# A change to a kernel

A Trainium2 kernel in raw Bass. Each change is traced through the code before it is run; then its result is given, and at the end why.

## The inputs

The reference program's inputs, by name, type and shape:

~~~text
dense_ctx: float32 [512, 16]
ids: int32 [512, 39]
tbl_0: float32 [1250, 16]
tbl_1: float32 [1000, 16]
tbl_2: float32 [125000, 16]
tbl_3: float32 [1250, 16]
tbl_4: float32 [1250, 16]
tbl_5: float32 [125000, 16]
tbl_6: float32 [125000, 16]
tbl_7: float32 [125000, 16]
tbl_8: float32 [125000, 16]
tbl_9: float32 [1250, 16]
tbl_10: float32 [1250, 16]
tbl_11: float32 [12500, 16]
tbl_12: float32 [12500, 16]
tbl_13: float32 [1000, 16]
tbl_14: float32 [1000, 16]
tbl_15: float32 [12500, 16]
tbl_16: float32 [1250, 16]
tbl_17: float32 [1250, 16]
tbl_18: float32 [12500, 16]
tbl_19: float32 [12500, 16]
tbl_20: float32 [12500, 16]
tbl_21: float32 [1250, 16]
tbl_22: float32 [12500, 16]
tbl_23: float32 [125000, 16]
tbl_24: float32 [125000, 16]
tbl_25: float32 [1250, 16]
tbl_26: float32 [125000, 16]
tbl_27: float32 [1250, 16]
tbl_28: float32 [12500, 16]
tbl_29: float32 [1000, 16]
tbl_30: float32 [125000, 16]
tbl_31: float32 [125000, 16]
tbl_32: float32 [12500, 16]
tbl_33: float32 [1000, 16]
tbl_34: float32 [125000, 16]
tbl_35: float32 [1000, 16]
tbl_36: float32 [1250, 16]
tbl_37: float32 [1250, 16]
tbl_38: float32 [12500, 16]
W_top1: float32 [272, 512]
b_top1: float32 [512]
W_top2: float32 [512, 256]
b_top2: float32 [256]
W_top3: float32 [256, 1]
L0_rec_w0: float32 [39, 39, 128]
L0_rec_w1: float32 [39, 64, 128]
L0_rec_w2: float32 [39, 64, 128]
L0_rec_b0: float32 [128]
L0_rec_b1: float32 [128]
L0_rec_b2: float32 [128]
~~~

## The kernel

This version passes the check below.

~~~python
import numpy as np
import concourse.bass as bass
from concourse import mybir
from contextlib import ExitStack
B, F, D = 512, 39, 16
SIZES = [1250, 1000, 125000, 1250, 1250, 125000, 125000, 125000, 125000, 1250, 1250, 12500, 12500,
         1000, 1000, 12500, 1250, 1250, 12500, 12500, 12500, 1250, 12500, 125000, 125000, 1250,
         125000, 1250, 12500, 1000, 125000, 125000, 12500, 1000, 125000, 1000, 1250, 1250, 12500]
S, HALF = 128, 64
BC = 32
N = BC * D
C = B // BC
GP, GB = 128, 10
FULL, PART = 120, 6
assert FULL * GB + (GP - FULL) * PART == F * BC and PART <= GB
T1 = -(-F // 2)
COPIES = 3
ROWS = COPIES * F
assert HALF - 1 + 2 * T1 - 1 < ROWS
T0 = 7
ANCHORS = [(0, F, 0), (F, 16, 25), (55, 9, 41), (HALF, 16, 6), (80, 3, 22), (83, 45, 32)]
def field_of(p, t):
    return (p % HALF + p // HALF * T1 + t) % F
def anchor_of(p):
    first, _, row = next(a for a in reversed(ANCHORS) if a[0] <= p)
    return (row + p - first) % F
def pairs_of_layer0():
    found = {}
    for t in range(T0):
        for p in range(S):
            pair = frozenset((anchor_of(p), field_of(p, t)))
            found.setdefault(pair, (p, t))
    assert len(found) == F * (F + 1) // 2
    return found
PARTS = [(0, 4), (4, 8), (8, 14), (14, T1)]
FIRST_PARTS = [(0, 2), (2, 4), (4, T0), (T0, 10), (10, 14), (14, 17), (17, T1)]
def part_of(t):
    return next(q for q, (first, end) in enumerate(PARTS) if first <= t < end)
DENSE = 16
H1, H2 = 512, 256
WHOLE, LOW_DVE, LOW_POOL = "whole", "low part by VectorE", "low part by GpSimd"
STACKED = "whole, its second tile split and stacked"
LETTER = {"w": WHOLE, "d": LOW_DVE, "p": LOW_POOL, "h": STACKED}
KINDS = {1: "pwppwpwddh", 0: "dwww", 2: "wdwpwpwpwh"}
def groups_of(layer, tiles, partitions):
    found, t = [], 0
    for letter in KINDS[layer]:
        n = min(2, tiles - t)
        found.append((layer, t, n, partitions[t:t + n], LETTER[letter]))
        t += n
    assert t == tiles
    return found
L1_GROUPS = groups_of(1, T1, [S] * (T1 - 1) + [HALF])
L0_GROUPS = groups_of(0, T0, [S] * T0)
L2_GROUPS = groups_of(2, T1, [S] * (T1 - 1) + [HALF])
BODY = L1_GROUPS + L0_GROUPS + L2_GROUPS
N1, N0 = len(L1_GROUPS), len(L0_GROUPS)
LAYER0 = range(N1, N1 + N0)
SPLIT = [i for i, g in enumerate(BODY) if g[4] in (LOW_DVE, LOW_POOL)]
STACKS = [i for i, g in enumerate(BODY) if g[4] == STACKED]
RING = 8
PART_RING = 3
TURN = -(-len(BODY) // RING) * RING
PART_TURN = -(-len(SPLIT) // PART_RING) * PART_RING
WHOLES = [i for i, g in enumerate(BODY) if g[4] in (WHOLE, STACKED)]
WEIGHT_ORDER = [*LAYER0, *range(N1), *range(N1 + N0, len(BODY))]
PAIRED = [0,2]
assert all(i % 2 == 0 and BODY[i][:1] == BODY[i + 1][:1] and BODY[i][3] == BODY[i + 1][3] for i in PAIRED)
LOW_LAG = 2
LATE = (LOW_DVE, STACKED)
COUNTED = {
    "all": lambda g: True,
    "split": lambda g: g[4] in (LOW_DVE, LOW_POOL),
    "stacked": lambda g: g[4] == STACKED,
    LOW_DVE: lambda g: g[4] == LOW_DVE,
    LOW_POOL: lambda g: g[4] == LOW_POOL,
}
def count(what, c, index):
    counts = COUNTED[what]
    in_layer0 = sum(counts(BODY[i]) for i in LAYER0)
    here = sum(counts(g) for g in BODY[:index + 1])
    if isinstance(c, int) and c == -1:
        return here - sum(counts(g) for g in L1_GROUPS)
    if isinstance(c, int) and c == C - 1 and index >= N1 + N0:
        here -= in_layer0
    return c * sum(counts(g) for g in BODY) + (in_layer0 + here)
def before_in_slot(c, position, ring, turn, members):
    back = 0
    while True:
        position -= ring
        if position < 0:
            position, back = position + turn, back + 1
        if position >= len(members):
            continue
        index = members[position]
        if isinstance(c, int):
            if c - back < -1:
                return None
            if c - back == -1 and index not in LAYER0:
                continue
            if c - back == C - 1 and index in LAYER0:
                continue
        return c - back, index
def dlrm_cin_kernel(nc, ids, base, tables, dense, w0a, w0b, b0, bx0, w1, b1, bx1, w2, b2,
                    wt1, bt1, wt2, bt2, wt3, out):
    fp32, fp32r, i32 = mybir.dt.float32, mybir.dt.float32r, mybir.dt.int32
    ALU, ACT, AX = mybir.AluOpType, mybir.ActivationFunctionType, mybir.AxisListType
    RELU = ACT.Relu
    ctx = ExitStack()
    with ctx:
        def sb(name, shape, dt=fp32):
            return ctx.enter_context(nc.sbuf_tensor(name, shape, dt))
        def bank(name):
            return ctx.enter_context(nc.psum_tensor(name, [128, N], fp32))
        def sem(name):
            return ctx.enter_context(nc.semaphore(name))
        x0_rows = nc.dram_tensor("x0_rows", [C, ROWS, N], fp32, kind="Internal")
        ids_sb = sb("ids_sb", [GP, C * GB], i32)
        base_sb = sb("base_sb", [GP, GB], i32)
        rows_sb = sb("rows_sb", [GP, C * GB], i32)
        gathered = sb("gathered", [GP, 2, GB * D])
        x0_same = sb("x0_same", [128, 2, N])
        x0_rep = sb("x0_rep", [128, 2 * T1, N])
        products = sb("products", [128, RING, 2, N])
        high = sb("high", [128, PART_RING, 2, N], fp32r)
        low = sb("low", [128, PART_RING, 2, N], fp32r)
        stacks = sb("stacks", [128, len(STACKS), N], fp32r)
        w_whole = sb("w_whole", [128, len(WHOLES), 2, S])
        w_stack_high = sb("w_stack_high", [128, len(STACKS), S], fp32r)
        w_stack_low = sb("w_stack_low", [S, len(STACKS), S], fp32r)
        w_high = sb("w_high", [128, len(SPLIT), 2, S], fp32r)
        w_low = sb("w_low", [128, len(SPLIT), 2, S], fp32r)
        b0_sb, bx0_sb = sb("b0_sb", [128, 1]), sb("bx0_sb", [128, 1])
        b1_sb, bx1_sb = sb("b1_sb", [128, 1]), sb("bx1_sb", [128, 1])
        b2_sb = sb("b2_sb", [128, 1])
        direct01 = sb("direct01", [128, N])
        direct2 = sb("direct2", [128, N])
        logit01 = sb("logit01", [128, B])
        logit2 = sb("logit2", [128, B])
        bt1_sb = sb("bt1_sb", [128, H1 // 128])
        bt2_sb = sb("bt2_sb", [128, H2 // 128])
        def staged(first, p, tiles):
            flat = x0_rep[0:p, T1:2 * T1, :].rearrange("p t n -> p (t n)")
            return flat[:, first * S:(first + tiles) * S].rearrange("p (t s) -> p t s", s=S)
        w0a_sb, w0b_sb, w0_sb = staged(0, S, T0), staged(T0, S, T0), staged(2 * T0, S, T0)
        w1_sb, w2_sb = staged(3 * T0, 128, T1), staged(3 * T0 + T1, 128, T1)
        w_sb = [w0_sb, w1_sb, w2_sb]
        wt1_sb = x0_rep[:, 0:2, 0:H1]
        wt1d_sb = x0_rep[0:DENSE, 2, 0:H1]
        dense_sb = x0_rep[0:DENSE, 3, 0:B]
        wt2_sb = x0_rep[:, 4:8, 0:H2]
        wt3_sb = x0_rep[:, 8, 0:H2 // 128]
        early_dense = products[0:DENSE, RING - 1, 0, :]
        early_wt1d = products[0:DENSE, RING - 1, 1, :]
        assert all(i % RING != RING - 1 for i in LAYER0)
        hidden1 = products[:, 0:2, :, :].rearrange("p a b n -> p (a b) n")
        hidden2 = products[:, 2, :, :]
        y_sb = products[0:1, 3, 0, :]
        z = [bank("z0"), bank("z1"), bank("z2")]
        xk = [bank("xk0"), bank("xk1")]
        spare = [bank("spare0"), bank("spare1"), bank("spare2")]
        EARLY = len(spare)
        z_hidden1 = [spare[0], spare[1], spare[2], z[0]]
        z_hidden2 = [z[1], xk[0]]
        z_y = xk[1]
        ids_loaded = sem("ids_loaded")
        rows_made = sem("rows_made")
        gather_done = [sem("gather_done0"), sem("gather_done1")]
        x0_written = sem("x0_written")
        w0_loaded = sem("w0_loaded")
        w0_added = sem("w0_added")
        w1_loaded = sem("w1_loaded")
        w2_loaded = sem("w2_loaded")
        w_rounded = sem("w_rounded")
        w_copied = sem("w_copied")
        biases_loaded = sem("biases_loaded")
        early_loaded = sem("early_loaded")
        top_loaded = sem("top_loaded")
        same_loaded = sem("same_loaded")
        first_loaded = [sem(f"first_loaded{q}") for q in range(len(FIRST_PARTS))]
        rep_loaded = [sem(f"rep_loaded{q}") for q in range(len(PARTS))]
        made = sem("made")
        rounded = sem("rounded")
        low_by = {LOW_DVE: sem("low_by_dve"), LOW_POOL: sem("low_by_pool")}
        stack_rounded, stack_low = sem("stack_rounded"), sem("stack_low")
        w_stack_rounded, w_stack_made = sem("w_stack_rounded"), sem("w_stack_made")
        used = sem("used")
        xk0_ready, xk1_ready = sem("xk0_ready"), sem("xk1_ready")
        direct0_ready, direct1_ready = sem("direct0_ready"), sem("direct1_ready")
        direct2_ready = sem("direct2_ready")
        logit01_ready, logit2_ready = sem("logit01_ready"), sem("logit2_ready")
        hidden1_done, hidden1_ready = sem("hidden1_done"), sem("hidden1_ready")
        hidden2_done, hidden2_ready = sem("hidden2_done"), sem("hidden2_ready")
        y_done, y_ready = sem("y_done"), sem("y_ready")
        stored = sem("stored")
        def write_x0(engine, c):
            engine.wait_ge(gather_done[c % 2], 16 * GB * (c // 2 + 1))
            for first, n, entries in ((0, FULL, GB), (FULL, GP - FULL, PART)):
                row = first * GB * D // N
                dst = x0_rows[bass.ds(c, 1), row:row + 1, :]
                dst = bass.AP(dst.tensor, dst.offset + first * GB * D % N,
                              [[entries * D, n], [F * N, COPIES], [1, entries * D]])
                src = gathered[first:first + n, c % 2, 0:entries * D]
                engine.dma_start(dst, src.unsqueeze(1).broadcast_to([n, COPIES, entries * D])) \
                    .then_inc(x0_written, 16)
        def load_same(engine, c, runs=ANCHORS):
            for p, n, row in runs:
                src = x0_rows[bass.ds(c, 1), row:row + 1, 0:N]
                src = bass.AP(src.tensor, src.offset, [[N, n], [1, N]])
                engine.dma_start(x0_same[p:p + n, c % 2, :], src).then_inc(same_loaded, 16)
        def load_replicated(engine, c, e, part, loaded):
            first, end = part
            src = x0_rows[bass.ds(c, 1), T1 * e + first:T1 * e + first + 1, :]
            src = bass.AP(src.tensor, src.offset, [[N, HALF], [1, (end - first) * N]])
            dst = x0_rep[e * HALF:(e + 1) * HALF, c % 2 * T1 + first:c % 2 * T1 + end, :]
            engine.dma_start(dst.rearrange("p t n -> p (t n)"), src).then_inc(loaded, 16)
        def part_slot(index):
            return SPLIT.index(index) % PART_RING
        def wait_slot(engine, c, index):
            before = before_in_slot(c, index, RING, TURN, range(len(BODY)))
            if before:
                kind = BODY[before[1]][4]
                if kind in low_by:
                    engine.wait_ge(low_by[kind], count(kind, *before))
                else:
                    engine.wait_ge(used, count("all", *before))
        def wait_part_slot(engine, c, index):
            before = before_in_slot(c, SPLIT.index(index), PART_RING, PART_TURN, SPLIT)
            if before:
                engine.wait_ge(used, count("all", *before))
        def low_part(engine, ops, c, index):
            _, _, n, (p, *_), kind = BODY[index]
            wait_part_slot(engine, c, index)
            engine.wait_ge(rounded, count("split", c, index))
            slot = part_slot(index)
            ops.tensor_tensor(low[0:p, slot, 0:n, :], products[0:p, index % RING, 0:n, :],
                              high[0:p, slot, 0:n, :].bitcast(fp32), ALU.subtract).then_inc(low_by[kind], 1)
        block = ctx.enter_context(nc.Block())
        WRITES = 2
        HELD = 5
        @block.sync
        def _(sp):
            sp.dma_start(ids_sb[:, :], ids).then_inc(ids_loaded, 16)
            sp.dma_start(w0a_sb, w0a).then_inc(w0_loaded, 16)
            sp.dma_start(w0b_sb, w0b).then_inc(w0_loaded, 16)
            write_x0(sp, 0)
            sp.wait_ge(x0_written, 16 * WRITES)
            load_same(sp, 0, ANCHORS[0::2])
            load_replicated(sp, 0, 0, FIRST_PARTS[0], first_loaded[0])
            for q in range(1, len(FIRST_PARTS)):
                if q == HELD:
                    sp.wait_ge(first_loaded[q - 2], 32)
                for e in range(2):
                    load_replicated(sp, 0, e, FIRST_PARTS[q], first_loaded[q])
            sp.wait_ge(x0_written, 16 * WRITES * 2)
            sp.wait_ge(same_loaded, 16 * len(ANCHORS))
            load_same(sp, 1)
            sp.wait_ge(w_copied, len(BODY))
            sp.wait_ge(w_stack_made, len(STACKS))
            for q, part in enumerate(PARTS):
                for e in range(2):
                    load_replicated(sp, 1, e, part, rep_loaded[q])
            sp.wait_ge(made, count("all", -1, N1 + N0 - 1))
            for c in range(2, C):
                write_x0(sp, c)
                sp.wait_ge(x0_written, 16 * WRITES * (c + 1))
                sp.wait_ge(same_loaded, 16 * len(ANCHORS) * c)
                load_same(sp, c)
                for q, part in enumerate(PARTS):
                    sp.wait_ge(rep_loaded[q], 32 * (c - 1))
                    sp.wait_ge(made, count("all", c - 2, N1 + N0 + (part[1] - 1) // 2))
                    for e in range(2):
                        load_replicated(sp, c, e, part, rep_loaded[q])
            sp.wait_ge(made, count("all", C - 2, len(BODY) - 1))
            sp.dma_start(dense_sb, dense).then_inc(top_loaded, 16)
            sp.dma_start(wt1_sb, wt1[0:256, :].rearrange("(t p) m -> p t m", p=128)).then_inc(top_loaded, 16)
            sp.dma_start(wt1d_sb, wt1[256:256 + DENSE, :]).then_inc(top_loaded, 16)
            sp.dma_start(wt2_sb, wt2.rearrange("(t p) m -> p t m", p=128)).then_inc(top_loaded, 16)
            sp.dma_start(wt3_sb, wt3).then_inc(top_loaded, 16)
            sp.wait_ge(y_ready, 1)
            sp.dma_start(out.rearrange("b a -> a b"), y_sb).then_inc(stored, 16)
            sp.wait_ge(stored, 16)
        @block.gpsimd
        def _(pool):
            def gather(c):
                if c >= 2:
                    pool.wait_ge(x0_written, 16 * WRITES * (c - 1))
                for j in range(GB):
                    row = rows_sb[:, c * GB + j:c * GB + j + 1]
                    pool.indirect_dma_start(out=gathered[:, c % 2, j * D:(j + 1) * D], out_offset=None, in_=tables,
                                            in_offset=bass.IndirectOffsetOnAxis(ap=row, axis=0)) \
                        .then_inc(gather_done[c % 2], 16)
            def body(c):
                for index in range(len(BODY)):
                    if index == N1 and c + 2 < C:
                        gather(c + 2)
                    if BODY[index][4] == LOW_POOL and not (c == C - 1 and index in LAYER0):
                        low_part(pool, nc.gpsimd, c, index)
            pool.wait_ge(ids_loaded, 32)
            nc.gpsimd.tensor_tensor(rows_sb[:, :].rearrange("p (c j) -> p c j", j=GB),
                                    ids_sb[:, :].rearrange("p (c j) -> p c j", j=GB),
                                    base_sb[:, :].unsqueeze(1).broadcast_to([GP, C, GB]),
                                    ALU.add).then_inc(rows_made, 1)
            pool.wait_ge(rows_made, 1)
            gather(0)
            gather(1)
            for index in LAYER0:
                if BODY[index][4] == LOW_POOL:
                    low_part(pool, nc.gpsimd, -1, index)
            for c in range(C):
                body(c)
        @block.vector
        def _(dve):
            def paired(c, index):
                return index in PAIRED and not (isinstance(c, int) and c == 0)
            def multiply(c, index):
                layer, t, n, (p, *_), _ = BODY[index]
                pair = paired(c, index)
                slots = products[0:p, index % RING, 0:n, :]
                if pair:
                    n += BODY[index + 1][2]
                    slots = products[0:p, index % RING:index % RING + 2, :, :].rearrange("p a b n -> p (a b) n")
                if layer == 0:
                    half = (c + 1) % 2
                    row = x0_same[0:p, bass.ds(half, 1), :].rearrange("p a n -> p (a n)")
                else:
                    half = c % 2
                    row = xk[layer - 1][0:p, :]
                rep = x0_rep[0:p, bass.ds(half * T1 + t, n), 0:N]
                nc.vector.tensor_tensor(slots, rep, row.unsqueeze(1).broadcast_to([p, n, N]),
                                        ALU.mult).then_inc(made, 1 + pair)
            def logits01(c):
                dve.wait_ge(direct1_ready, c + 1)
                nc.vector.tensor_reduce(logit01[:, bass.ds(c * BC, BC)],
                                        direct01[:, :].rearrange("s (b d) -> s b d", d=D),
                                        axis=AX.X, op=ALU.add).then_inc(logit01_ready, 1)
            def logits2(c):
                dve.wait_ge(direct2_ready, c + 1)
                nc.vector.tensor_reduce(logit2[:, bass.ds(c * BC, BC)],
                                        direct2[:, :].rearrange("s (b d) -> s b d", d=D),
                                        axis=AX.X, op=ALU.add).then_inc(logit2_ready, 1)
            def make_low(c, index):
                index %= len(BODY)
                if index in STACKS:
                    dve.wait_ge(stack_rounded, count("stacked", c, index))
                    at = STACKS.index(index)
                    nc.vector.tensor_tensor(stacks[HALF:128, at, :], products[0:HALF, index % RING, 1, :],
                                            stacks[0:HALF, at, :].bitcast(fp32), ALU.subtract).then_inc(stack_low, 1)
                else:
                    low_part(dve, nc.vector, c, index)
            def wait_first(t, tiles):
                for part, loaded in zip(FIRST_PARTS, first_loaded):
                    if t <= part[0] < t + tiles:
                        dve.wait_ge(loaded, 32)
            def body(c, indices):
                late = []
                if not (isinstance(c, int) and c < 1):
                    late = [(c - 1, i - len(BODY)) for i in range(len(BODY) - LOW_LAG, len(BODY))
                            if BODY[i][4] in LATE]
                for index in indices:
                    layer, t, n, _, kind = BODY[index]
                    if layer == 1:
                        if t == 0:
                            dve.wait_ge(xk0_ready, c + 1)
                        if isinstance(c, int) and c == 0:
                            wait_first(t, n + 2 * (index in PAIRED))
                        elif t == PARTS[part_of(t)][0]:
                            dve.wait_ge(rep_loaded[part_of(t)], 32 * c)
                    if layer == 0:
                        if t == 0:
                            dve.wait_ge(same_loaded, 16 * len(ANCHORS) * (c + 2))
                        if isinstance(c, int) and c == -1:
                            wait_first(t, n)
                        elif t == PARTS[part_of(t)][0]:
                            dve.wait_ge(rep_loaded[part_of(t)], 32 * (c + 1))
                    if layer == 2 and t == 0:
                        while late:
                            make_low(*late.pop(0))
                        dve.wait_ge(xk1_ready, c + 1)
                    if not paired(c, index - 1):
                        wait_slot(dve, c, index)
                        if paired(c, index):
                            wait_slot(dve, c, index + 1)
                        multiply(c, index)
                    if kind in LATE:
                        late.append((c, index))
                    while late and late[0][1] <= index - LOW_LAG:
                        make_low(*late.pop(0))
                    if index == 8 and not (isinstance(c, int) and c == 0):
                        logits2(c - 1)
                    if index == N1 + N0 + 4:
                        logits01(c)
                if isinstance(c, int) and c in (-1, C - 1):
                    while late:
                        make_low(*late.pop(0))
            everything = range(len(BODY))
            dve.wait_ge(w0_loaded, 32)
            nc.vector.tensor_tensor(w0_sb, w0a_sb, w0b_sb, ALU.add).then_inc(w0_added, 1)
            dve.wait_ge(w0_added, 1)
            for n_taken, index in enumerate(WEIGHT_ORDER):
                layer, t, n, (p, *_), kind = BODY[index]
                if index == 0:
                    dve.wait_ge(gather_done[0], 16 * GB)
                    dve.wait_ge(w1_loaded, 16)
                if index == N1 + N0:
                    dve.wait_ge(w2_loaded, 16)
                if index in WHOLES:
                    nc.vector.tensor_copy(w_whole[0:p, WHOLES.index(index), 0:n, :],
                                          w_sb[layer][0:p, t:t + n, :]).then_inc(w_copied, 1)
                else:
                    at = SPLIT.index(index)
                    dve.wait_ge(w_rounded, sum(i in SPLIT for i in WEIGHT_ORDER[:n_taken + 1]))
                    nc.vector.tensor_tensor(w_low[0:p, at, 0:n, :], w_sb[layer][0:p, t:t + n, :],
                                            w_high[0:p, at, 0:n, :].bitcast(fp32),
                                            ALU.subtract).then_inc(w_copied, 1)
            for at, index in enumerate(STACKS):
                layer, t = BODY[index][:2]
                dve.wait_ge(w_stack_rounded, at + 1)
                nc.vector.tensor_tensor(w_stack_low[:, at, :], w_sb[layer][:, t + 1, :],
                                        w_stack_high[:, at, :].bitcast(fp32), ALU.subtract) \
                    .then_inc(w_stack_made, 1)
            body(-1, LAYER0)
            body(0, everything)
            with dve.Fori(1, C - 1) as c:
                body(c, everything)
            body(C - 1, [i for i in everything if i not in LAYER0])
            logits2(C - 1)
        @block.tensor
        def _(pe):
            tiles = [T0, T1, T1]
            def contract(c, index):
                layer, t, n, partitions, kind = BODY[index]
                slot, out = index % RING, z[layer][:, :]
                if kind == STACKED:
                    at, stack = WHOLES.index(index), STACKS.index(index)
                    pe.wait_ge(made, count("all", c, index))
                    nc.tensor.matmul(out, w_whole[:, at, 0, :], products[:, slot, 0, :], start=False, stop=False)
                    pe.wait_ge(stack_low, count("stacked", c, index))
                    nc.tensor.matmul(out, w_stack_high[:, stack, :], stacks[:, stack, :], start=False, stop=False)
                    mm = nc.tensor.matmul(out, w_stack_low[:, stack, :], stacks[:, stack, :],
                                          start=False, stop=True)
                elif kind == WHOLE:
                    at = WHOLES.index(index)
                    pe.wait_ge(made, count("all", c, index))
                    for i, p in enumerate(partitions):
                        mm = nc.tensor.matmul(out, w_whole[0:p, at, i, :], products[0:p, slot, i, :],
                                              start=(t + i == 0), stop=(t + i == tiles[layer] - 1))
                else:
                    at, part = SPLIT.index(index), part_slot(index)
                    pe.wait_ge(rounded, count("split", c, index))
                    for i, p in enumerate(partitions):
                        nc.tensor.matmul(out, w_high[0:p, at, i, :], high[0:p, part, i, :],
                                         start=(t + i == 0), stop=False)
                        nc.tensor.matmul(out, w_low[0:p, at, i, :], high[0:p, part, i, :], start=False, stop=False)
                    pe.wait_ge(low_by[kind], count(kind, c, index))
                    for i, p in enumerate(partitions):
                        mm = nc.tensor.matmul(out, w_high[0:p, at, i, :], low[0:p, part, i, :],
                                              start=False, stop=(t + i == tiles[layer] - 1))
                mm.then_inc(used, 1)
            def body(c, indices):
                first = isinstance(c, int) and c == 0
                for index in indices:
                    layer, t = BODY[index][:2]
                    if t == 0 and layer == 0 and not (isinstance(c, int) and c < 0):
                        pe.wait_ge(direct0_ready, c + 1)
                    if t == 0 and layer == 1 and not first:
                        pe.wait_ge(direct1_ready, c)
                    if t == 0 and layer == 2 and not first:
                        pe.wait_ge(direct2_ready, c)
                    contract(c, index)
            everything = range(len(BODY))
            pe.wait_ge(early_loaded, 32)
            pe.wait_ge(x0_written, 16 * WRITES)
            for m in range(EARLY):
                nc.tensor.matmul(z_hidden1[m][:, :], early_wt1d[:, m * 128:(m + 1) * 128], early_dense,
                                 start=True, stop=False)
            pe.wait_ge(w_copied, len(BODY))
            pe.wait_ge(w_stack_made, len(STACKS))
            body(-1, LAYER0)
            body(0, everything)
            with pe.Fori(1, C - 1) as c:
                body(c, everything)
            body(C - 1, range(N1))
            def add_logits(m, source, logits, cols, stop=False):
                return nc.tensor.matmul(z_hidden1[m][:, cols], wt1_sb[:, source, m * 128:(m + 1) * 128],
                                        logits[:, cols], start=False, stop=stop)
            before_last, of_last = slice(0, B - BC), slice(B - BC, B)
            pe.wait_ge(top_loaded, 16 * 5)
            pe.wait_ge(direct0_ready, C)
            for m in range(EARLY, H1 // 128):
                nc.tensor.matmul(z_hidden1[m][:, :], wt1d_sb[:, m * 128:(m + 1) * 128], dense_sb,
                                 start=True, stop=False)
            pe.wait_ge(logit01_ready, C - 1)
            pe.wait_ge(logit2_ready, C - 1)
            for m in range(H1 // 128):
                add_logits(m, 0, logit01, before_last)
                add_logits(m, 1, logit2, before_last)
            body(C - 1, range(N1 + N0, len(BODY)))
            pe.wait_ge(logit01_ready, C)
            for m in range(H1 // 128):
                add_logits(m, 0, logit01, of_last)
            pe.wait_ge(logit2_ready, C)
            for m in range(H1 // 128):
                add_logits(m, 1, logit2, of_last, stop=True).then_inc(hidden1_done, 1)
            for k in range(H1 // 128):
                pe.wait_ge(hidden1_ready, k + 1)
                for m in range(H2 // 128):
                    mm = nc.tensor.matmul(z_hidden2[m][:, :], wt2_sb[:, k, m * 128:(m + 1) * 128], hidden1[:, k, :],
                                          start=(k == 0), stop=(k == H1 // 128 - 1))
                    if k == H1 // 128 - 1:
                        mm.then_inc(hidden2_done, 1)
            for k in range(H2 // 128):
                pe.wait_ge(hidden2_ready, k + 1)
                mm = nc.tensor.matmul(z_y[0:1, :], wt3_sb[:, k:k + 1], hidden2[:, k, :],
                                      start=(k == 0), stop=(k == H2 // 128 - 1))
            mm.then_inc(y_done, 1)
        @block.scalar
        def _(act):
            act.dma_start(base_sb[:, :], base).then_inc(ids_loaded, 16)
            act.dma_start(b0_sb[:, :], b0).then_inc(biases_loaded, 16)
            act.dma_start(bx0_sb[:, :], bx0).then_inc(biases_loaded, 16)
            act.dma_start(b1_sb[:, :], b1).then_inc(biases_loaded, 16)
            act.dma_start(bx1_sb[:, :], bx1).then_inc(biases_loaded, 16)
            act.dma_start(b2_sb[:, :], b2).then_inc(biases_loaded, 16)
            for staging, w, loaded in ((w1_sb, w1, w1_loaded), (w2_sb, w2, w2_loaded)):
                act.dma_start(staging, w).then_inc(loaded, 16)
            act.dma_start(early_dense, dense).then_inc(early_loaded, 16)
            act.dma_start(early_wt1d, wt1[256:256 + DENSE, :]).then_inc(early_loaded, 16)
            act.dma_start(bt1_sb[:, :], bt1).then_inc(biases_loaded, 16)
            act.dma_start(bt2_sb[:, :], bt2).then_inc(biases_loaded, 16)
            def relu(out, in_, bias):
                return nc.scalar.activation(out, in_, RELU, bias=bias)
            def round_high(c, index):
                _, _, n, (p, *_), _ = BODY[index]
                if index in STACKS:
                    at = STACKS.index(index)
                    if not (isinstance(c, int) and c == 0):
                        act.wait_ge(used, count("all", c - 1, index))
                    act.wait_ge(made, count("all", c, index))
                    nc.scalar.activation(stacks[0:HALF, at, :], products[0:HALF, index % RING, 1, :],
                                         ACT.Copy).then_inc(stack_rounded, 1)
                    return
                slot = part_slot(index)
                wait_part_slot(act, c, index)
                act.wait_ge(made, count("all", c, index))
                nc.scalar.activation(high[0:p, slot, 0:n, :], products[0:p, index % RING, 0:n, :],
                                     ACT.Copy).then_inc(rounded, 1)
            def after_layer0(c):
                act.wait_ge(used, count("all", c, N1 + N0 - 1))
                relu(xk[0][HALF:S, :], z[0][HALF:S, :], bx0_sb[HALF:S, :])
                relu(xk[0][0:HALF, :], z[0][HALF:S, :], bx0_sb[HALF:S, :]).then_inc(xk0_ready, 1)
                if not (isinstance(c, int) and c < 0):
                    act.wait_ge(logit01_ready, c + 1)
                relu(direct01[0:HALF, :], z[0][0:HALF, :], b0_sb[0:HALF, :]).then_inc(direct0_ready, 1)
            def after_layer1(c):
                act.wait_ge(used, count("all", c, N1 - 1))
                relu(xk[1][0:HALF, :], z[1][0:HALF, :], bx1_sb[0:HALF, :])
                relu(xk[1][HALF:S, :], z[1][0:HALF, :], bx1_sb[0:HALF, :]).then_inc(xk1_ready, 1)
                relu(direct01[HALF:S, :], z[1][HALF:S, :], b1_sb[HALF:S, :]).then_inc(direct1_ready, 1)
            def after_layer2(c, first=False):
                act.wait_ge(used, count("all", c, len(BODY) - 1))
                if not first:
                    act.wait_ge(logit2_ready, c)
                relu(direct2[:, :], z[2][:, :], b2_sb[:, :]).then_inc(direct2_ready, 1)
            def body(c):
                first, last = isinstance(c, int) and c == 0, isinstance(c, int) and c == C - 1
                for index in range(len(BODY)):
                    if index == 4 and not first:
                        after_layer2(c - 1, first=isinstance(c, int) and c == 1)
                    if index == N1 + 2:
                        after_layer1(c)
                    if index == N1 + N0 + 4 and not last:
                        after_layer0(c)
                    if index in SPLIT + STACKS and not (last and index in LAYER0):
                        round_high(c, index)
            for n_taken, index in enumerate(WEIGHT_ORDER):
                layer, t, n, (p, *_), kind = BODY[index]
                if index == N1:
                    act.wait_ge(w0_added, 1)
                if index == 0:
                    act.wait_ge(w1_loaded, 16)
                if index == N1 + N0:
                    act.wait_ge(w2_loaded, 16)
                if index in STACKS:
                    nc.scalar.activation(w_stack_high[:, STACKS.index(index), :], w_sb[layer][:, t + 1, :],
                                         ACT.Copy).then_inc(w_stack_rounded, 1)
                if index in SPLIT:
                    nc.scalar.activation(w_high[0:p, SPLIT.index(index), 0:n, :],
                                         w_sb[layer][0:p, t:t + n, :], ACT.Copy).then_inc(w_rounded, 1)
            act.wait_ge(biases_loaded, 16 * 7)
            act.wait_ge(x0_written, 16 * WRITES)
            load_same(act, 0, ANCHORS[1::2])
            load_replicated(act, 0, 1, FIRST_PARTS[0], first_loaded[0])
            for index in LAYER0:
                if index in SPLIT:
                    round_high(-1, index)
            write_x0(act, 1)
            after_layer0(-1)
            body(0)
            body(1)
            with act.Fori(2, C - 2) as c:
                body(c)
            body(C - 2)
            body(C - 1)
            after_layer2(C - 1)
            for m in range(H1 // 128):
                act.wait_ge(hidden1_done, m + 1)
                relu(hidden1[:, m, :], z_hidden1[m][:, :], bt1_sb[:, m:m + 1]).then_inc(hidden1_ready, 1)
            for m in range(H2 // 128):
                act.wait_ge(hidden2_done, m + 1)
                relu(hidden2[:, m, :], z_hidden2[m][:, :], bt2_sb[:, m:m + 1]).then_inc(hidden2_ready, 1)
            act.wait_ge(y_done, 1)
            nc.scalar.activation(y_sb, z_y[0:1, :], ACT.Copy).then_inc(y_ready, 1)
def kernel(**inputs):
    import numpy as _np
    import concourse.bacc as _bacc
    from concourse import mybir as _mybir
    from concourse.bass_utils import run_bass_kernel_spmd as _run
    a = {k: _np.asarray(v) for k, v in inputs.items()}
    p, j = _np.arange(GP)[:, None], _np.arange(GB)[None, :]
    entry = _np.where(p < FULL, p * GB + j, FULL * GB + (p - FULL) * PART + _np.minimum(j, PART - 1))
    field, batch = entry // BC, entry % BC
    ids = a["ids"][_np.arange(C)[None, :, None] * BC + batch[:, None, :], field[:, None, :]].reshape(GP, C * GB)
    starts = _np.concatenate([[0], _np.cumsum(SIZES)[:-1]]).astype(_np.int32)
    base = starts[field]
    tables = _np.concatenate([a[f"tbl_{f}"] for f in range(F)], axis=0)
    at0a, at0b = _np.full((S, T0), F * F), _np.full((S, T0), F * F)
    for p, t in pairs_of_layer0().values():
        x, y = anchor_of(p), field_of(p, t)
        at0a[p, t] = x * F + y
        if x != y:
            at0b[p, t] = y * F + x
    p, t = _np.arange(S)[:, None], _np.arange(T1)[None, :]
    p = _np.where((p >= HALF) & (t == T1 - 1), p - HALF, p)
    at1 = field_of(p, t) * HALF + p % HALF
    order = _np.concatenate([_np.arange(HALF, S), _np.arange(HALF)])
    w0 = _np.concatenate([a["L0_rec_w0"].reshape(F * F, S), _np.zeros((1, S), _np.float32)])[:, order]
    b0, b1 = a["L0_rec_b0"][order], a["L0_rec_b1"]
    arrays = {
        "ids": ids, "base": base, "tables": tables, "dense": a["dense_ctx"].T,
        "w0a": w0[at0a], "w0b": w0[at0b],
        "b0": b0.reshape(S, 1), "bx0": _np.tile(b0[HALF:], 2).reshape(S, 1),
        "w1": a["L0_rec_w1"].reshape(F * HALF, S)[at1], "b1": b1.reshape(S, 1), "bx1": _np.tile(b1[:HALF], 2).reshape(S, 1),
        "w2": a["L0_rec_w2"].reshape(F * HALF, S)[at1], "b2": a["L0_rec_b2"].reshape(S, 1),
        "wt1": a["W_top1"], "bt1": a["b_top1"].reshape(H1 // 128, 128).T,
        "wt2": a["W_top2"], "bt2": a["b_top2"].reshape(H2 // 128, 128).T,
        "wt3": a["W_top3"].reshape(H2 // 128, 128).T,
    }
    nc = _bacc.Bacc("TRN2", target_bir_lowering=False, num_devices=1)
    sent, args = {}, []
    for name, v in arrays.items():
        v = _np.ascontiguousarray(v)
        sent[f"in_{name}"] = v
        args.append(nc.dram_tensor(f"in_{name}", v.shape, _mybir.dt.from_np(v.dtype), kind="ExternalInput").ap())
    args.append(nc.dram_tensor("out_y", (B, 1), _mybir.dt.float32, kind="ExternalOutput").ap())
    dlrm_cin_kernel(nc, *args)
    return _run(nc, [sent], core_ids=[0]).results[0]["out_y"]
~~~

## The check

Each version is built for the chip and then run in the instruction-level simulator with its race detector on. The run must end, and the outputs must be finite and agree with the reference within bounds. A version can fail by a data race, a semaphore race, a deadlock, NaN or inf, wrong values, a read of memory that it has not written, or a refusal by the build. The simulator fills memory that was never written with NaN and refuses most reads of bytes that still belong to an earlier tile.

## Change 1, to the kernel above

~~~diff
--- before.py
+++ after.py
@@ -33,7 +33,8 @@
     assert len(found) == F * (F + 1) // 2
     return found
 PARTS = [(0, 4), (4, 8), (8, 14), (14, T1)]
-FIRST_PARTS = [(0, 2), (2, 4), (4, T0), (T0, 10), (10, 14), (14, 17), (17, T1)]
+FIRST_PARTS = [(4, 6), (0, 4), (6, 9), (9, 12), (12, 16), (16, T1)]
+SELECTED = [0, 1, 2, 3, 6]
 def part_of(t):
     return next(q for q, (first, end) in enumerate(PARTS) if first <= t < end)
 DENSE = 16
@@ -67,6 +68,9 @@
 PAIRED = [0,2]
 assert all(i % 2 == 0 and BODY[i][:1] == BODY[i + 1][:1] and BODY[i][3] == BODY[i + 1][3] for i in PAIRED)
 LOW_LAG = 2
+SEL_SLOT = 6
+assert all(i % RING != SEL_SLOT for i in LAYER0)
+WARM = min(WHOLES.index(i) for i in LAYER0 if i in WHOLES)
 LATE = (LOW_DVE, STACKED)
 COUNTED = {
     "all": lambda g: True,
@@ -102,7 +106,7 @@
                 continue
         return c - back, index
 def dlrm_cin_kernel(nc, ids, base, tables, dense, w0a, w0b, b0, bx0, w1, b1, bx1, w2, b2,
-                    wt1, bt1, wt2, bt2, wt3, out):
+                    wt1, bt1, wt2, bt2, wt3, sel, out):
     fp32, fp32r, i32 = mybir.dt.float32, mybir.dt.float32r, mybir.dt.int32
     ALU, ACT, AX = mybir.AluOpType, mybir.ActivationFunctionType, mybir.AxisListType
     RELU = ACT.Relu
@@ -153,11 +157,14 @@
         early_dense = products[0:DENSE, RING - 1, 0, :]
         early_wt1d = products[0:DENSE, RING - 1, 1, :]
         assert all(i % RING != RING - 1 for i in LAYER0)
+        selector = products[:, SEL_SLOT, :, :].rearrange("p a n -> p (a n)")[:, 0:len(SELECTED) * S] \
+            .rearrange("p (t s) -> p t s", s=S)
         hidden1 = products[:, 0:2, :, :].rearrange("p a b n -> p (a b) n")
         hidden2 = products[:, 2, :, :]
         y_sb = products[0:1, 3, 0, :]
         z = [bank("z0"), bank("z1"), bank("z2")]
         xk = [bank("xk0"), bank("xk1")]
+        selected_in = [z[1], z[2], xk[0], xk[1]]
         spare = [bank("spare0"), bank("spare1"), bank("spare2")]
         EARLY = len(spare)
         z_hidden1 = [spare[0], spare[1], spare[2], z[0]]
@@ -174,6 +181,8 @@
         w_rounded = sem("w_rounded")
         w_copied = sem("w_copied")
         biases_loaded = sem("biases_loaded")
+        sel_loaded = sem("sel_loaded")
+        selected = sem("selected")
         early_loaded = sem("early_loaded")
         top_loaded = sem("top_loaded")
         same_loaded = sem("same_loaded")
@@ -237,7 +246,8 @@
                               high[0:p, slot, 0:n, :].bitcast(fp32), ALU.subtract).then_inc(low_by[kind], 1)
         block = ctx.enter_context(nc.Block())
         WRITES = 2
-        HELD = 5
+        HELD = 3
+        WRITTEN_AFTER = 4
         @block.sync
         def _(sp):
             sp.dma_start(ids_sb[:, :], ids).then_inc(ids_loaded, 16)
@@ -248,10 +258,12 @@
             load_same(sp, 0, ANCHORS[0::2])
             load_replicated(sp, 0, 0, FIRST_PARTS[0], first_loaded[0])
             for q in range(1, len(FIRST_PARTS)):
-                if q == HELD:
+                if q >= HELD:
                     sp.wait_ge(first_loaded[q - 2], 32)
                 for e in range(2):
                     load_replicated(sp, 0, e, FIRST_PARTS[q], first_loaded[q])
+                if q == WRITTEN_AFTER:
+                    write_x0(sp, 1)
             sp.wait_ge(x0_written, 16 * WRITES * 2)
             sp.wait_ge(same_loaded, 16 * len(ANCHORS))
             load_same(sp, 1)
@@ -329,6 +341,15 @@
                 rep = x0_rep[0:p, bass.ds(half * T1 + t, n), 0:N]
                 nc.vector.tensor_tensor(slots, rep, row.unsqueeze(1).broadcast_to([p, n, N]),
                                         ALU.mult).then_inc(made, 1 + pair)
+            def multiply_selected(index):
+                _, t, n, (p, *_), _ = BODY[index]
+                out = products[0:p, index % RING, 0:n, :]
+                for i in range(n):
+                    at = SELECTED.index(t + i)
+                    dve.wait_ge(selected, at + 1)
+                    done = nc.vector.tensor_tensor(out[0:p, i, :], selected_in[at % len(selected_in)][0:p, :],
+                                                   x0_same[0:p, 0, :], ALU.mult)
+                done.then_inc(made, 1)
             def logits01(c):
                 dve.wait_ge(direct1_ready, c + 1)
                 nc.vector.tensor_reduce(logit01[:, bass.ds(c * BC, BC)],
@@ -370,7 +391,8 @@
                         if t == 0:
                             dve.wait_ge(same_loaded, 16 * len(ANCHORS) * (c + 2))
                         if isinstance(c, int) and c == -1:
-                            wait_first(t, n)
+                            if t not in SELECTED:
+                                dve.wait_ge(first_loaded[0], 32)
                         elif t == PARTS[part_of(t)][0]:
                             dve.wait_ge(rep_loaded[part_of(t)], 32 * (c + 1))
                     if layer == 2 and t == 0:
@@ -381,7 +403,10 @@
                         wait_slot(dve, c, index)
                         if paired(c, index):
                             wait_slot(dve, c, index + 1)
-                        multiply(c, index)
+                        if isinstance(c, int) and c == -1 and t in SELECTED:
+                            multiply_selected(index)
+                        else:
+                            multiply(c, index)
                     if kind in LATE:
                         late.append((c, index))
                     while late and late[0][1] <= index - LOW_LAG:
@@ -468,15 +493,33 @@
                     if t == 0 and layer == 2 and not first:
                         pe.wait_ge(direct2_ready, c)
                     contract(c, index)
+            def keep_busy(times):
+                for _ in range(times):
+                    nc.tensor.matmul(z[0][:, :], w_whole[:, WARM, 0, :],
+                                     w_whole[:, WARM:WARM + 2, :, :].rearrange("p w t s -> p (w t s)"), start=True, stop=True)
+            def select(at):
+                nc.tensor.matmul(selected_in[at % len(selected_in)][:, :], selector[:, at, :], x0_same[:, 0, :],
+                                 start=True, stop=True).then_inc(selected, 1)
             everything = range(len(BODY))
             pe.wait_ge(early_loaded, 32)
-            pe.wait_ge(x0_written, 16 * WRITES)
             for m in range(EARLY):
                 nc.tensor.matmul(z_hidden1[m][:, :], early_wt1d[:, m * 128:(m + 1) * 128], early_dense,
                                  start=True, stop=False)
+            pe.wait_ge(w_copied, N0)
+            pe.wait_ge(gather_done[0], 16 * GB)
+            keep_busy(3)
+            pe.wait_ge(sel_loaded, 16)
+            pe.wait_ge(same_loaded, 16 * len(ANCHORS))
+            for at in range(len(selected_in)):
+                select(at)
             pe.wait_ge(w_copied, len(BODY))
             pe.wait_ge(w_stack_made, len(STACKS))
-            body(-1, LAYER0)
+            body(-1, LAYER0[:1])
+            for at in range(len(selected_in), len(SELECTED)):
+                pe.wait_ge(made, count("all", -1, N1))
+                select(at)
+            body(-1, LAYER0[1:])
+            keep_busy(3)
             body(0, everything)
             with pe.Fori(1, C - 1) as c:
                 body(c, everything)
@@ -524,6 +567,7 @@
             act.dma_start(b2_sb[:, :], b2).then_inc(biases_loaded, 16)
             for staging, w, loaded in ((w1_sb, w1, w1_loaded), (w2_sb, w2, w2_loaded)):
                 act.dma_start(staging, w).then_inc(loaded, 16)
+            act.dma_start(selector, sel).then_inc(sel_loaded, 16)
             act.dma_start(early_dense, dense).then_inc(early_loaded, 16)
             act.dma_start(early_wt1d, wt1[256:256 + DENSE, :]).then_inc(early_loaded, 16)
             act.dma_start(bt1_sb[:, :], bt1).then_inc(biases_loaded, 16)
@@ -594,7 +638,6 @@
             for index in LAYER0:
                 if index in SPLIT:
                     round_high(-1, index)
-            write_x0(act, 1)
             after_layer0(-1)
             body(0)
             body(1)
@@ -646,6 +689,11 @@
         "wt2": a["W_top2"], "bt2": a["b_top2"].reshape(H2 // 128, 128).T,
         "wt3": a["W_top3"].reshape(H2 // 128, 128).T,
     }
+    sel = _np.zeros((S, len(SELECTED), S), _np.float32)
+    for at, t in enumerate(SELECTED):
+        for p in range(S):
+            sel[next(q for q in range(S) if anchor_of(q) == field_of(p, t)), at, p] = 1
+    arrays["sel"] = sel
     nc = _bacc.Bacc("TRN2", target_bir_lowering=False, num_devices=1)
     sent, args = {}, []
     for name, v in arrays.items():
~~~

### Trace

1. The hunks, in order.
 - FIRST_PARTS becomes (4,6),(0,4),(6,9),(9,12),(12,16),(16,20); SELECTED = 0,1,2,3,6.
 - SEL_SLOT 6, an assert over LAYER0, WARM.
 - New input `sel`; `selector` is a view of products slot 6, 640 of its 1024 columns.
 - `selected_in` = banks z1, z2, xk0, xk1. New semaphores `sel_loaded`, `selected`.
 - HELD 3 with `q >= HELD`; `write_x0(sp, 1)` moves from the scalar queue to sync after q=4.
 - Vector: `multiply_selected`; the layer 0 waits of c=-1 change.
 - PE: `keep_busy`, `select`, new waits; the `x0_written` wait is removed.
 - Scalar: selector load added, `write_x0(act, 1)` removed.
 - Host: `sel` array.

2. Constants. KINDS[1] has 10 letters, KINDS[0] 4, KINDS[2] 10; T1=20, T0=7. N1=10, N0=4, LAYER0 = 10..13, BODY = 24. L0 groups: 10 = (t0,n2,d), 11 = (t2,n2,w), 12 = (t4,n2,w), 13 = (t6,n1,w). Their slots mod 8: 2,3,4,5. SEL_SLOT 6 is free of them, so the assert holds. RING-1 = 7 holds the early dense data. SELECTED covers t 0,1,2,3 and 6; t=4,5 (group 12) come from the loaded replica.

3. Selector life. `act.dma_start(selector, sel)` writes products slot 6; PE reads it in `select` 0..4. Who overwrites slot 6 next? Index 6 at c=0. `wait_slot` for (0,6): position -2 → +24 = 22, back 1, c-back=-1, 22 not in LAYER0, continue; 14, not in LAYER0; 6, no; -2→22 back 2, c-back=-2 <-1 → None. No wait in `wait_slot`. So is the last select ordered before DVE's multiply of index 6? DVE in group 13 waits `selected` ≥5, which the fifth matmul raises on completion. That precedes index 6 in DVE order. Closed by `dve.wait_ge(selected, at + 1)`. Slot 7: early matmuls precede selects on PE, in order, so covered likewise.

4. Selector shape: products[:,6,:,:] is [128,2,512] → 1024, [0:640] → [128,5,128]. sel is (128,5,128) float32. The DMA is [128,5,128] both sides. Legal. Matmul lhsT fp32 [128,128], moving `x0_same[:, 0, :]` fp32 [128,512], output one bank of 512 fp32. Legal size, and same dtypes as the existing whole matmuls.

5. Selection values. out[p] = sum over q of sel[q,at,p]·x0_same[q] = x0 row anchor_of(q) = field_of(p,t). The `next` needs every field present in anchors: (0,39,0) covers all for p 0..38, though later anchors override from 39 on. All 39 exist. x0_same rows must be fully written for all 128: runs 0..38, 39..54, 55..63, 64..79, 80..82, 83..127; complete. NaN times 0 risk: x0_same has half 0 loaded and `same_loaded` ≥ 96 waits all six. Can `same_loaded` reach 96 with another DMA? load_same(sp,1) waits for 96 first. Closed. fp32 matmul with a 0/1 selector passes values at fp32 matmul accuracy; the plain `whole` path already relies on that.

6. `multiply_selected` product: selected[p] (field at t) times x0_same (anchor). Same as layer 0 `rep * row`; in c=-1 half=(c+1)%2=0. Operands: one PSUM input, one SBUF, output SBUF: legal per the Trainium skill's PSUM page, which limits VectorE to one PSUM tensor input. p=128. `done.then_inc(made,1)` follows the second multiply only; does `made` cover the first? Both are on VectorE, and the skill's VectorE page describes each operation starting after the previous drains, and the queue as strict FIFO; completion of the second therefore comes after the first. The base kernel uses the same shape in `relu(xk[0]...)` pairs on ScalarE. Does the simulator's race detector accept this? Writers on one in-order engine followed by an increment by the later one is the pattern of `xk0_ready`, so it holds.

7. Bank order. Select 0..3 go to z1, z2, xk0, xk1; select 4 (at%4=0) to z1. Rewriting z1 requires DVE's read of select 0 done: `pe.wait_ge(made, count("all", -1, N1))`. count: here = sum BODY[:11]=11, minus 10 → 1. made≥1 means group 10 done, i.e. the at=0 and 1 reads. Good. Deadlock check: group 10 needs selected 1,2, issued earlier. Group 10's low by DVE: LOW_LAG 2 needs `rounded`, fine.

8. Who writes those banks afterwards? z1: body(0) group 0 of layer 1 start=True on z1. It waits `made` for (0,0)≥ count = 4+1 = 5, after group 13's read on DVE (fourth increment). Paired: multiply of 0 increments 2. Fine. But index 0 is "w": `contract(0,0)` waits made≥5. Closed. z2: layer 2 much later. xk0: `after_layer0(-1)` waits used ≥ count(all,-1,13)=4; used 4 follows group 13's made, so DVE reads of xk0 (at=2, group 11) are done. xk1: similarly later.

9. z0 and `keep_busy`. First keep_busy(3) writes z0 with start/stop before layer 0 starts, same engine; group 10 start=True clears the bank. Fine. Second `keep_busy(3)` after `body(-1, LAYER0[1:])` writes z[0] start=True, once the layer 0 sums stand in z[0]. Who reads z[0]? `after_layer0(-1)`: `act.wait_ge(used, count("all", -1, 13))` = 4, then `relu(xk[0][HALF:S], z[0][HALF:S])`, three reads with `direct0_ready` raised on the last. Does PE wait for ACT between contract(-1,13) and keep_busy? `body` waits `direct0_ready` only for layer 0 at c ≥ 0, and that comes later, in body(0) index 10. No wait in `keep_busy`. So PE's warm matmul writes z0, bank × quadrants all, while ScalarE reads it. The operand is w_whole, so the values would also be overwritten.

10. Can anything else order it? The last `mm.then_inc(used,1)` of group 13 is the signal for ACT; PE goes straight on to keep_busy with no wait in between. body(0) index 0 waits made 5, after the keep_busy. DVE's index 0 multiply waits xk0_ready ≥ 1, but that is after keep_busy in PE order. So nothing orders them: ACT starts after `used` = 4, while three matmuls, overwriting z0, are already next in PE's queue. The Trainium skill's PSUM page states that TensorE write against ScalarE read in the same bank × quadrant raises a collision. The missing order holds on every schedule.

11. The first keep_busy operands. `w_whole[:, WARM:WARM+2]`: WHOLES = indices w/h: layer 1 p/d aside: 0,3,6,9; then 11,12,13; WARM = 4. w_whole[:,4:6,:,:] → 512 columns, groups 11 and 12, n=2 each, all written by w_copied ≥ 4 (WEIGHT_ORDER begins with LAYER0). No unwritten reads.

12. Remaining places. Sync: x0_rep half 0 is written over no staging (T1..2·T1 is the second half). `write_x0(sp,1)` waits gather_done[1]≥160; gather(1) is unconditional. x0_written ≥64 follows, fine. wait_first in c=0: index 0 t=0, tiles 4: part (0,4). t=4: none with first 4..8 except (4,6) and (6,9), tiles 4; t=8: (9,12); t=12: (12,16); t=14, none; t=16: (16,20). Group t=8,n=2 waits (9,12), covers 8 via (6,9) waited earlier. first_loaded[0] for (4,6) ≥32: one DMA from sync, one from ACT. Good. HELD waits: q=3 on [1], q=4 on [2], q=5 on [3], all issued earlier. ScalarE's loads are not blocked.

13. Weighing. The selector slot, the selected banks and the moved write all close. The second `keep_busy` on z[0] against ScalarE's `after_layer0(-1)` reads does not: no wait orders them, and both become ready at the same moment. The forecast is a data race in PSUM bank z0, reported ahead of the wrong values it would bring.

Verdict before the run: it fails with a data race (chance of passing: 4 in 100).

### Result

The version failed with a data race.

~~~text
PsumBankConflict: PSUM bank conflict (core 0): Activation READ(z0) and the earlier PE WRITE(z0) both use PSUM bank 0, partitions 64-95, and nothing orders them: the earlier instruction is PE instruction #25 and engine Activation is only synchronized with PE instructions through #22.
Prior Instruction I-1866 :  PE Matmult out=[dt.float32@z0_set:[[512, 128], [1, 512]]] in=[dt.float32@w_whole_set+1024:[[3328, 128], [1, 512]], dt.float32@w_whole_set+1024:[[3328, 128], [1, 128]]] start_tensor_calc=True stop_tensor_calc=True tile_size=(128, 128) tile_position=(0, 0) 
Current Instruction I-2419 : ACT Activation wait:S[used]>=4 out=[dt.float32@xk0_set+32768:[[512, 64], [1, 512]]] in=[dt.float32@z0_set+32768:[[512, 64], [1, 512]], dt.float32@bx0_sb_set+64:[[1, 64], [1, 1]], 1, 0] func=ActivationFunctionType.Relu 
~~~

## Trying a fix

Steps 9 and 10 found it: PE instruction #25, I-1866, is the last matmul of the second `keep_busy(3)`; #22 is group 13's last matmul, which brings `used` to the 4 that I-2419 awaits before reading z0. The warm writes need another bank.

~~~diff
--- before.py
+++ after.py
@@ -496,5 +496,5 @@
             def keep_busy(times):
                 for _ in range(times):
-                    nc.tensor.matmul(z[0][:, :], w_whole[:, WARM, 0, :],
+                    nc.tensor.matmul(z[2][:, :], w_whole[:, WARM, 0, :],
                                      w_whole[:, WARM:WARM + 2, :, :].rearrange("p w t s -> p (w t s)"), start=True, stop=True)
             def select(at):
~~~

Bank z2 is free at both calls: the first precedes `select(1)` on PE, and the second follows group 13's wait for `made` at 4, after VectorE has read the selected values. The next use is layer 2's first matmul at c=0, with `start=True`, in PE order. ScalarE reads z2 only after that layer. The remaining risk is a fault in the later body that the stop hid; the retraced waits and counts show none. Chance of passing: 90 in 100.

The patched version passed the check.

The run confirms that the patched version passes the simulator's check; it was not run on a chip. The patch cures the fault and adds no wait: the warm matmuls keep their count, operands and place. It moves the first `keep_busy(3)` to z2 as well, where z0 was safe, because group 10 starts z0 afresh on PE. No part of the change is given up.

## Why change 1 failed

The Trainium skill's PSUM page forbids PE and ScalarE from touching one bank × quadrant at once, so a wait must order them. Before the change PE next wrote z0 at index 10 of `body(0, everything)`, behind `pe.wait_ge(direct0_ready, c + 1)`. A chip could be harmed (not run): that page gives error 1004 and wrong data for a collision, and the warm product could replace sums not yet read.

The trace in hindsight. The forecast before the first run was right. Steps 9 and 10 decided it: nothing holds PE between group 13's increment of `used` and the second `keep_busy`.

Step 8 is false in "index 0 is "w": `contract(0,0)` waits made≥5": the first letter of "pwppwpwddh" is p, so PE waits `rounded` ≥ 2. It is also false in "multiply of 0 increments 2": `paired` is false at c=0, so it adds 1. Step 10 repeats "body(0) index 0 waits made 5". The bank z1 is safe all the same, since PE has waited `made` ≥ 4 for group 13.

Step 11 is false in "0,3,6,9": the layer 1 members of WHOLES are 1, 4, 6, 9. WARM is still 4, as the trace has it.

Step 6 credits the VectorE page with the strict FIFO; the PSUM page states it, and the VectorE page adds that an operation which is not held starts before the previous one has drained.

The patched version's pass bears out, for the simulator, the closing of the doubts on the selector slot, the select banks and the moved `write_x0`.

To carry over. When a PE write to PSUM is added, filler or not, check that every other engine's access to the same bank and quadrant is ordered before it or after it; the increment that releases a reader does not hold PE back.
